# A change to a kernel

A Trainium2 kernel in raw Bass. Each change is traced through the code before it is run; then its result is given, and at the end why.

## The inputs

From the reference program:

~~~python
kernel_name = 'mk_gps_d1_gnn_r32_65b0d6'
~~~

The reference program's inputs, by name, type and shape:

~~~text
x: float32 [3125, 256]
src: int32 [53125]
dst: int32 [53125]
edge_weight: float32 [53125]
L0_gnn_W: float32 [256, 256]
L0_gnn_b: float32 [256]
L0_mix_Wqkv: float32 [768, 256]
L0_mix_ln1_g: float32 [256]
L0_mix_ln1_b: float32 [256]
L0_mix_W1: float32 [256, 256]
L0_mix_b1: float32 [256]
L0_mix_W2: float32 [256, 256]
L0_mix_b2: float32 [256]
L0_mix_ln2_g: float32 [256]
L0_mix_ln2_b: float32 [256]
L0_ffn_Wr: float32 [256, 8]
L0_ffn_br: float32 [8]
L0_ffn_W1: float32 [8, 256, 512]
L0_ffn_b1: float32 [8, 512]
L0_ffn_W2: float32 [8, 512, 256]
L0_ffn_b2: float32 [8, 256]
L0_ffn_gamma: float32 [256]
L0_ffn_beta: float32 [256]
~~~

## The kernel

This version passes the check below. Parts that the changes do not touch are left out, as marked.

~~~python
import concourse.bass as bass
from concourse import mybir
from contextlib import ExitStack, contextmanager
def gps_layer_program(nc, x, row, col, weight, gnn_wT, gnn_b, qkv_wT, ln1_g, ln1_b, mix_w1T, mix_b1,
                      mix_w2T, mix_b2, ln2_g, ln2_b, router_w, router_b, exp_w1, exp_b1, exp_w2, exp_b2,
                      ffn_g, ffn_b, out, xg_dram):
    f32, bf16, i32, u32 = mybir.dt.float32, mybir.dt.bfloat16, mybir.dt.int32, mybir.dt.uint32
    f32r = mybir.dt.float32r
    ALU, ACT, AX = mybir.AluOpType, mybir.ActivationFunctionType, mybir.AxisListType
    P = 128
    N, C = out.shape
    TILES = x.shape[0] // P
# ... lines 13 to 16 left out
    CC = C // P
# ... lines 18 to 22 left out
    EK = row.shape[1]
    GC = 13
    NG = EK // GC
    LC = 64
    assert NG * GC == EK and NG % 4 == 0 and TILES + GC + (TILES * (P - 1)) // P <= LC
    GS = 4
    SETS = NG // GS
    CH = GS * GC
    QS4, CQ = SETS // 2, 2 * CH
    assert CQ <= P and CH <= P // 2 and QS4 * TILES <= 512 and 2 * SETS * TILES + TILES <= 512 and NG // 2 * TILES <= 512
    HAND = 6
    HANDS = 3
    RC = HANDS * HAND
    ROUNDS = 2 * PAIRS
    COLS = -(-(EK + TILES - 1) // HAND) * HAND
    TAIL = COLS // HAND - ROUNDS * HANDS
    assert TAIL == 2 and COLS <= 512
    VE = P + HH
    NH = TOPK * FJ
    BLK = 2 * P
# ... lines 43 to 45 left out
    assert NBLK == PAIRS and NBLK % 2 == 0 and NH == 8
    ctx = ExitStack()
    with ctx:
        def sb(name, shape, dt=f32):
            return scope.enter_context(nc.sbuf_tensor(name, shape, dt))
        def sem(name):
            return ctx.enter_context(nc.semaphore(name))
# ... lines 53 to 59 left out
        RS = sb("RS", [P, TILES])
# ... lines 61 to 68 left out
        iota_c = sb("iota_c", [P, COLS])
# ... lines 70 to 73 left out
        zeros = sb("zeros", [P, P])
        RW = sb("RW", [P, CC, NE])
        RB = sb("RB", [1, NE])
        mhalf = sb("mhalf", [P, 1])
        scope = ctx.enter_context(ExitStack())
        until_ffn = scope
        XT = sb("XT", [P, CC, 2, P])
# ... lines 81 to 88 stand in the diff
        B1C = sb("B1C", [P, CC])
        iota_i = sb("iota_i", [P, COLS], i32)
# ... lines 91 to 101 stand in the diff
        EROW = sb("EROW", [P, EK], i32)
        ECOL = sb("ECOL", [P, EK], i32)
# ... lines 104 to 111 stand in the diff
        TMPI = sb("TMPI", [P, EK], i32)
        LANE = sb("LANE", [P, EK])
# ... lines 114 to 129 stand in the diff
        TCH = sb("TCH", [P, SETS, TILES])
        LINC = sb("LINC", [P, SETS, TILES])
        LOFF = sb("LOFF", [P, SETS, TILES])
        LREL = sb("LREL", [P, SETS, TILES])
# ... lines 134 to 140 stand in the diff
        LB = sb("LB", [P, NG, TILES])
        DCB = sb("DCB", [P, NG, TILES])
        NBI = sb("NBI", [P, TILES], i32)
        NBF = sb("NBF", [P, TILES])
        CBI = sb("CBI", [P, TILES])
        CB = sb("CB", [P, TILES])
# ... lines 147 to 164 stand in the diff
        NK = sb("NK", [P, 2, C])
        EXK = sb("EXK", [P, 2, C])
        KS = sb("KS", [P, 2, C])
        NQ = sb("NQ", [P, CC, 2 * P])
        QR = sb("QR", [P, CC, 2 * P])
# ... lines 170 to 212 left out
        W2H = sb("W2H", [P, NH, C], f32r)
        W2L = sb("W2L", [P, NH, C], f32r)
        HFH = [HFH0, sb("HFH1", [P, NH, BLK], f32r)]
        HFL = [HFL0, sb("HFL1", [P, NH, BLK], f32r)]
# ... lines 217 to 222 stand in the diff
        ones_ready = sem("ones_ready")
        pool_const = sem("pool_const")
        dve_const = sem("dve_const")
        stats_done = sem("stats_done")
# ... lines 227 to 238 left out
        oh_made = sem("oh_made")
# ... lines 240 to 251 left out
        rank_read = [sem(f"rank_read{s}") for s in range(2)]
# ... lines 253 to 255 left out
        lh_ready = sem("lh_ready")
        as_ready = sem("as_ready")
        ap_ready = sem("ap_ready")
        oi_ready = [sem(f"oi_ready{s}") for s in range(4)]
        grp_done = sem("grp_done")
        gs_ready = [sem(f"gs_ready{j}") for j in range(2)]
        oj_ready = [sem(f"oj_ready{j}") for j in range(2)]
        placed = [sem(f"placed{j}") for j in range(2)]
        lanes_ready = sem("lanes_ready")
# ... lines 265 to 327 left out
        w1_split = sem("w1_split")
        b2_ready = sem("b2_ready")
        res_ready = sem("res_ready")
        v3_ready = sem("v3_ready")
# ... lines 332 to 338 stand in the diff
        def toks(t, n=P):
            return bass.ds(t * P, n)
        X_PARTS = ((0, TILES // 2), (TILES // 2, TILES))
        BATCHES = ((0, 6), (6, 14), (14, 22), (22, TILES))
# ... lines 343 to 348 stand in the diff
            return next(n for n, (lo, hi) in enumerate(BATCHES) if lo <= t < hi)
        def with_block(b):
            return [t for t in (AHEAD + 2 * b, AHEAD + 2 * b + 1) if t < TILES]
        iota_ps, ew_ps = bank[4][:, 0:P], bank[5][:, 0:EK]
        def first_of(i):
            return isinstance(i, int) and i == 0
        def per_chunk(m, i, s, n):
            return m[:, bass.ds((4 * i + s) * GC, GC)].rearrange("p (k o) -> p k o", o=1).to_broadcast([P, GC, n])
        def per_row(n):
            return iota_ps[:, 0:n].rearrange("p (o m) -> p o m", o=1).to_broadcast([P, GC, n])
        class Chain:
            def __init__(self, eng, s):
                self.eng, self.s, self.n, self.local = eng, s, 0, 0
            def mark(self, ins):
                ins.then_inc(self.s, 1)
                self.n = self.n + 1
                self.local += 1
            def settle(self):
                self.eng.wait_ge(self.s, self.n)
            def link(self, ins):
                self.mark(ins)
                self.settle()
            @contextmanager
            def loop(self, trips, per, first=0):
                base = self.n
                with self.eng.Fori(first, first + trips) as i:
                    self.n, self.local = i * per + (base - first * per), 0
                    yield i
                    assert self.local == per, (self.local, per)
                self.n = base + trips * per
        @block.sync
        def _(sp):
            sp.dma_start(EROW[:, :], row).then_inc(e_in, 16)
            sp.dma_start(ECOL[:, :], col).then_inc(e_in, 16)
            sp.dma_start(EW[:, :], weight).then_inc(e_in, 16)
            for n, (lo, hi) in enumerate(X_PARTS):
                sp.dma_start(X[:, lo * C:hi * C].rearrange("p (t c) -> p t c", c=C),
# ... lines 386 to 393 stand in the diff
                             (FG, ffn_g), (FB, ffn_b), (GNB[:, :], gnn_b)):
                sp.dma_start(dst, src.to_broadcast([P, C])).then_inc(w_in, 16)
            sp.dma_start(B1C[:, :], mix_b1).then_inc(w_in, 16)
            sp.dma_start(RW[:, :, :], router_w.rearrange("(c p) o -> p c o", p=P)).then_inc(w_in, 16)
            sp.dma_start(RB[:, :], router_b).then_inc(w_in, 16)
            def store_xg(h, q, n=2):
                for s in range(n):
                    sp.wait_ge(xg_evac[s], 2 * h + (q + 1))
                sp.dma_start(xg_dram[bass.ds((4 * h + 2 * q) * P, n * P), :].rearrange("(t p) c -> p t c", p=P),
                             XGS[:, q, 0:n, :]).then_inc(xg_out[q], 16)
            with sp.Fori(0, PAIRS // 2) as h:
                store_xg(h, 0)
# ... lines 406 to 411 stand in the diff
                sp.dma_start(FW1A[:, e, :, :], exp_w1[e, :, :].rearrange("(c p) f -> p c f", p=P)).then_inc(up_in, 16)
            sp.wait_ge(topi_ready, 1)
            chosen = [sp.value_load(RI[0:1, e:e + 1], min_val=0, max_val=NE - 1) for e in range(TOPK)]
            for e, v in enumerate(chosen):
                sp.dma_start(FW2[:, e * FJ:(e + 1) * FJ, :], exp_w2[bass.ds(v, 1), :, :].rearrange("e (j p) d -> p (e j) d", p=P)).then_inc(down_in, 16)
            for e, v in enumerate(chosen):
                sp.dma_start(FB2[:, e, :], exp_b2[bass.ds(v, 1), :].to_broadcast([P, C])).then_inc(b2_in, 16)
            def store_out(b, s, rows=P):
                sp.wait_ge(yo_ready[s], b + 1)
                sp.dma_start(out[bass.ds((2 * b + s) * P, rows), :], YO[0:rows, s, :]).then_inc(out_done[s], 16)
            with sp.Fori(0, NBLK) as b:
# ... lines 423 to 425 left out
            for s in range(2):
                sp.wait_ge(out_done[s], 16 * (NBLK + (s == 0)))
        @block.gpsimd
        def _(pool):
            chain = Chain(pool, pool_step)
            chain.mark(pool.iota(iota_i[:, :], pattern=[[1, COLS]], base=0, channel_multiplier=0))
            chain.mark(pool.iota(local_i[:, :], pattern=[[0, 1]], base=0, channel_multiplier=1))
            chain.settle()
# ... lines 434 to 436 left out
            for m in (ident, ones, zeros, before_me, hmask):
                chain.mark(pool.memset(m[:, :], 0.0 if m.name in ("ident", "zeros") else 1.0))
# ... lines 439 to 443 left out
            chain.settle()
# ... lines 445 to 457 left out
            for h in range(2):
# ... lines 459 to 461 left out
                for kind in range(2):
                    for u in range(2):
                        groups = TRI[:, 2 * (kind + 1) + h, u * P // 2:u * P // 2 + CH].rearrange("p (j k) -> p j k", k=GC)
                        chain.mark(pool.affine_select(out=groups, in_=groups, compare_op=ALU.is_ge, fill=0.0,
                                                      base=h * CH + kind * GC - 1, pattern=[[GC, GS], [0, GC]],
                                                      channel_multiplier=-1))
            chain.settle()
            pool.tensor_copy(iota_c[:, :], iota_i[:, :]).then_inc(pool_const, 1)
            def rank_table(n):
                pool.tensor_tensor(MT[:, n, :, :], TP[:, n, :].rearrange("p (b o) -> p b o", o=1).to_broadcast([P, TILES, GC]),
                                   MK[:, :].rearrange("p (o k) -> p o k", o=1).to_broadcast([P, TILES, GC]), ALU.mult).then_inc(m_ready, 1)
# ... lines 473 to 478 stand in the diff
                pool.tensor_tensor(EE[0:P // 2, n, :, :, :],
                                   m[0:P // 2, :, :].rearrange("p s (o b) -> p s o b", o=1).to_broadcast([P // 2, SETS, GS, TILES]),
                                   first_chunk, ALU.mult).then_inc(ee_ready, 1)
            pool.wait_ge(w_in, WEIGHTS_IN)
            chain.link(pool.tensor_tensor(L2B, L2B, GNB[:, :], ALU.add))
            for t in range(TILES):
                pool.wait_ge(xn_ready, t + 1)
                pool.tensor_tensor(X[:, tile(t)], X[:, tile(t)], L2B, ALU.add).then_inc(x_biased, 1)
            def columns_and_rows(i):
                for s in range(4):
# ... lines 489 to 495 stand in the diff
            def gather(c):
                r, at = divmod(c, RC)
                k = at % HAND
                if r and k % 2 == 0:
                    pair = (c - RC) // 2
                    pool.wait_ge(chunk_mm[pair % 2], pair // 2 + 1)
                pool.indirect_dma_start(RING[:, at, :], None, xg_dram,
                                        bass.IndirectOffsetOnAxis(ap=SIX[:, c:c + 1], axis=0)
                                        ).then_inc(gathered[at // HAND], 16)
# ... lines 505 to 507 left out
            for c in range(COLS):
# ... lines 509 to 521 left out
                residuals(t)
                rstd3(t - 2, t % 2)
            rstd3(TILES - 2, 1)
            rstd3(TILES - 1, 0)
        @block.scalar
        def _(act):
            act.wait_ge(pool_const, 1)
            act.activation(warm[0:1, 0:1], eps_ln[0:1, 0:1], ACT.Sqrt)
            act.wait_ge(counted, 1)
            act.copy(CNT[0:CQ, :, :], bank[6][0:CQ, 0:QS4 * TILES].rearrange("p (s b) -> p s b", b=TILES)).then_inc(cnt_ready, 1)
            act.wait_ge(aggr_done, 1)
            act.activation(SD[:, :], MV[:, :, 1], ACT.Sqrt, bias=eps_ln[:, 0:1]).then_inc(std_ready, 1)
            act.wait_ge(rstd_ready, 1)
            def normalise(t):
                act.activation(XN[:, tile(t)], X[:, tile(t)], ACT.Identity, bias=NM[:, t:t + 1],
                               scale=RS[:, t:t + 1]).then_inc(xn_ready, 1)
            def xg_evacuate(t):
# ... lines 539 to 542 left out
                act.copy(XGS[:, q, s, :], bank[1 + s][:, 0:C]).then_inc(xg_evac[s], 1)
            def xg_tile(t):
# ... lines 545 to 547 left out
                act.copy(XT[:, :, s, :], bank[3 * s][:, 0:C].rearrange("p (c n) -> p c n", n=P)).then_inc(xt_ready[s], 1)
# ... lines 549 to 554 left out
            for t in range(TILES):
                xg_tile(t)
                if t == LB_AFTER:
                    for n in range(2):
                        act.wait_ge(el_done, n + 1)
                        act.copy(LB[:, n * NG // 2:(n + 1) * NG // 2, :],
                                 bank[6 + n][:, 0:NG // 2 * TILES].rearrange("p (g b) -> p g b", b=TILES)).then_inc(lb_ready, 1)
            xg_evacuate(TILES - 2)
# ... lines 563 to 572 stand in the diff
                act.activation(OI[:, s, :, :], LD[:, :, :], ACT.Relu, scale=-1.0, bias=ones[:, 0:1]).then_inc(oi_ready[s], 1)
            def evacuate(i, j):
                act.wait_ge(placed[j], i)
                for u in range(2):
                    s = 2 * j + u
                    act.wait_ge(grp_done, 4 * i + (s + 1))
# ... lines 579 to 592 stand in the diff
                act.wait_ge(g_done[s], PAIRS + (s == 0))
            def loop_a(i, slots):
                m = len(slots)
                act.wait_ge(a_tp, i + 1)
                if i:
                    act.wait_ge(q_done, i)
                act.copy(XT[:, :, 0:m, :], bank[0][:, 0:m * C].rearrange("p (s c n) -> p c s n", c=CC, n=P)).then_inc(a_xt, 1)
# ... lines 600 to 602 left out
                for s in slots:
                    act.wait_ge(kv_done[s], i + 1)
                    nk = act.activation(NK[:, s, :], bank[2 + s][:, 0:C], ACT.Relu, scale=-1.0)
# ... lines 606 to 608 left out
                    act.copy(VX[:, s, :, 0:P], bank[2 + s][:, C:2 * C].rearrange("p (c n) -> p c n", n=P))
                act.wait_ge(nk_ready, i + 1)
                act.activation(EXK[:, 0:m, :], NK[:, 0:m, :], ACT.Exp, scale=-1.0).then_inc(ek_ready, 1)
# ... lines 612 to 616 left out
                act.activation(NQ[:, :, 0:n], q, ACT.Relu, scale=-1.0).then_inc(nq_ready, 1)
                act.activation(QR[:, :, 0:n], q, ACT.Relu)
                act.wait_ge(nq_ready, i + 1)
                act.activation(EQ[:, :, 0:n], NQ[:, :, 0:n], ACT.Exp, scale=-1.0).then_inc(eq_ready, 1)
# ... lines 621 to 626 left out
            def b_normalise(i, slots):
# ... lines 628 to 630 left out
                for s in slots:
                    ins = act.activation(XS[:, s, :], TX[:, s, :], ACT.Identity, bias=NM2[:, s:s + 1],
                                         scale=RS2[:, 0, s:s + 1])
                ins.then_inc(x1_ready, 1)
            def b_hidden(i, slots):
# ... lines 636 to 640 left out
                for c in range(CC):
                    ins = act.activation(XT[:, c, 0:len(slots), :], turned[:, :, c, :], ACT.Identity,
                                         bias=L1B[:, c:c + 1], scale=L1G[:, c:c + 1])
# ... lines 644 to 670 left out
            def ffn_deviation(n):
                lo, hi = BATCHES[n]
                act.wait_ge(f_var, n + 1)
                act.activation(SD[:, lo:hi], MV[:, lo:hi, 1], ACT.Sqrt, bias=eps_ln[:, 0:1]).then_inc(f_sd, 1)
            def ffn_normalise(ts):
                for t in ts:
                    act.wait_ge(f_rstd, batch_of(t) + 1)
                    act.activation(XN[:, tile(t)], X[:, tile(t)], ACT.Identity, bias=NM[:, t:t + 1],
                                   scale=RS[:, t:t + 1]).then_inc(f_xn, 1)
            def ffn_high(ts):
                for t in ts:
                    act.wait_ge(f_tp, t + 1)
                    act.copy(QH[:, :, toks(t)], turned_tile(t).rearrange("p (c n) -> p c n", n=P)).then_inc(f_qh, 1)
# ... lines 684 to 721 left out
        def _(dve):
# ... lines 723 to 740 left out
            def tile_statistics(t, done):
                V.bn_stats(ST[:, bass.ds(t * 6, 6)], X[:, tile(t)]).then_inc(done, 1)
# ... lines 743 to 750 left out
            dve.wait_ge(e_in, 48)
            chain.link(V.tensor_scalar(EBI[:, :], EROW[:, :], 7, None, ALU.arith_shift_right))
            chain.link(V.tensor_copy(EBF[:, :], EBI[:, :]))
            for b in range(TILES):
                V.tensor_scalar(OH[:, b, :], EBF[:, :], iota[:, b:b + 1], None, ALU.is_equal).then_inc(oh_made, 1)
            for n, (lo, hi) in enumerate(X_PARTS):
                dve.wait_ge(x_in[n], 16)
                for t in range(lo, hi):
# ... lines 759 to 761 left out
            chain.settle()
# ... lines 763 to 765 left out
            NQ01 = 2 * SETS * TILES
            dve.wait_ge(prefix_done, 1)
            chain.mark(V.tensor_copy(flat2(F01I), bank[4][:, 0:NQ01]))
            chain.mark(V.tensor_scalar(NBF[:, :], bank[4][:, NQ01:NQ01 + TILES], float(P - 1), None, ALU.add))
            chain.settle()
            dve.wait_ge(std_ready, 1)
            chain.link(V.reciprocal(RS[:, :], SD[:, :]))
            V.scalar_tensor_tensor(out=NM[:, :], in0=MV[:, :, 0], scalar=-1.0, in1=RS[:, :],
                                   op0=ALU.mult, op1=ALU.mult).then_inc(rstd_ready, 1)
            chain.mark(V.tensor_scalar(flat2(F01I), flat2(F01I), 7, None, ALU.arith_shift_right))
            chain.mark(V.tensor_copy(NBI[:, :], NBF[:, :]))
            chain.settle()
            chain.mark(V.tensor_copy(flat2(F01), flat2(F01I)))
            chain.mark(V.tensor_scalar(NBI[:, :], NBI[:, :], 7, None, ALU.arith_shift_right))
            chain.settle()
# ... lines 781 to 783 left out
            chain.settle()
            chain.mark(V.tensor_tensor_scan(flat(LINC), flat(RS8), flat(TCH), 0.0, ALU.mult, ALU.add))
            chain.mark(V.tensor_tensor_scan(CBI[:, :], ones[:, 0:TILES], NBF[:, :], 0.0, ALU.mult, ALU.add))
            chain.settle()
            chain.mark(V.tensor_tensor(flat(LOFF), flat(LINC), flat(TCH), ALU.subtract))
            chain.mark(V.tensor_tensor(CB[:, :], CBI[:, :], NBF[:, :], ALU.subtract))
            chain.settle()
            chain.mark(V.tensor_tensor(flat(LREL), flat(LOFF), F0, ALU.subtract))
            chain.mark(V.tensor_tensor(CBD[:, :], CB[:, :], ident[:, 0:TILES], ALU.mult))
            chain.settle()
            chain.mark(V.scalar_tensor_tensor(out=flat(S0), in0=flat(LREL), scalar=float(P), in1=bank[7][:, 0:SETS * TILES],
                                              op0=ALU.mult, op1=ALU.add))
            chain.mark(V.tensor_reduce(CBP[:, :], CBD[:, :], AX.X, ALU.add))
            chain.settle()
            chain.link(V.tensor_copy(flat(S0I), flat(S0)))
            for half, mask in ((0, P - 1), (1, (LC - 1) * P)):
                rows = flat(S0I)[half * P // 2:(half + 1) * P // 2, :]
                chain.mark(V.tensor_scalar(rows, rows, mask, None, ALU.bitwise_and))
            chain.settle()
            V.tensor_copy(flat(TP), flat(S0I)).then_inc(tp_ready, 1)
            V.tensor_scalar(CMP[:, :], iota_c[:, :], CBP[:, 0:1], None, ALU.is_ge).then_inc(bid_cmp, 1)
            chain.link(V.tensor_tensor(DC[:, :, :], CB[:, :].rearrange("p (o b) -> p o b", o=1).to_broadcast([P, SETS, TILES]),
# ... lines 806 to 815 stand in the diff
                    dve.wait_ge(lb_ready, n + 1)
                    dve.wait_ge(ed_done, n + 1)
                    part = slice(n * half, (n + 1) * half)
                    V.scalar_tensor_tensor(out=DCB[:, part, :].rearrange("p g b -> p (g b)"),
                                           in0=LB[:, part, :].rearrange("p g b -> p (g b)"), scalar=local_p[:, 0:1],
                                           in1=bank[6 + n][:, 0:half * TILES], op0=ALU.is_le, op1=ALU.mult).then_inc(ed_read, 1)
# ... lines 822 to 824 left out
                for u in range(2):
                    of_u = JMAP[u * LC:(u + 1) * LC, :].rearrange("p (g u) -> p g u", u=2)[:, :, u]
                    chain.mark(V.tensor_copy(JPAIR[u * LC:(u + 1) * LC, :], of_u))
                chain.settle()
            def column_buckets():
                dve.wait_ge(bid_sum, 1)
                whole = ROUNDS * RC
                chain.link(V.tensor_scalar(BID[0:1, 0:ROUNDS, 0:RC], bank[6][0:1, 0:whole].rearrange("p (r c) -> p r c", c=RC),
                                           -1.0, float(C), ALU.add, ALU.mult))
                V.tensor_scalar(BID[0:1, ROUNDS, 0:COLS - whole], bank[6][0:1, whole:COLS],
                                -1.0, float(C), ALU.add, ALU.mult).then_inc(bid_ready, 1)
                dve.wait_ge(bid_ready, 1)
            def slot_rank(g):
                at = lambda s: bass.ds((2 * g + s) * GC, GC)
                so_far = chain.n
                for s in range(2):
# ... lines 841 to 888 stand in the diff
            dve.wait_ge(table_done, 1)
            chain.mark(V.tensor_copy(SW[:, :], bank[6][:, 0:COLS]))
            chain.link(V.tensor_copy(SPI[:, :], bank[7][:, 0:COLS]))
            chain.mark(V.tensor_scalar(SLI[:, :], SPI[:, :], P - 1, None, ALU.bitwise_and))
            V.tensor_scalar(SIX[:, :], SPI[:, :], 7, None, ALU.arith_shift_right).then_inc(slots_ready, 1)
            chain.settle()
            chain.link(V.tensor_copy(SLO[:, :], SLI[:, :]))
            def targets(r, cols=RC):
                _, base = nc.values_load_multi_w_load_instructions(
                    BID[0:1, bass.ds(r, 1), 0:cols].rearrange("p a c -> p (a c)"), engines=[mybir.EngineType.DVE],
                    min_val=0, max_val=(TILES - 1) * C,
                    skip_runtime_bounds_check_because="BID counts the buckets whose first column is at or before the "
                    "column, less one: the first bucket starts at column 0, so it lies in 0 .. TILES - 1, times C")
                return base
            def select(t, k):
                at = bass.ds(t * HAND + k, 1)
                ins = V.tensor_scalar(SEL[:, t % 2, k, :], iota[:, :], SLO[:, at], SW[:, at], ALU.is_equal, ALU.mult)
                if k == HAND - 1:
                    ins.then_inc(sel_ready, 1)
            def add(base, c):
                pair, half = divmod(c, 2)
                if half == 0:
                    dve.wait_ge(chunk_mm[pair % 2], pair // 2 + 1)
                if c:
                    dve.wait_ge(x_added, c)
                xt = X[:, bass.ds(base[c % RC], C)]
                V.tensor_tensor(xt, bank[6 + pair % 2][:, half * C:(half + 1) * C], xt, ALU.add).then_inc(x_added, 1)
            def hand(base, r, h, ks=range(HAND)):
                t = r * HANDS + h
                for k in ks:
                    add(base, t * HAND + k)
                    if t + 2 < COLS // HAND:
# ... lines 921 to 960 left out
            def b_attend(i, slots):
# ... lines 962 to 965 left out
                ps = lambda s: bank[1 + s][:, 0:CC * VE].rearrange("p (c n) -> p c n", n=VE)
# ... lines 967 to 978 left out
            def b_x1(i, slots):
# ... lines 980 to 982 left out
                V.scalar_tensor_tensor(out=NM2[:, 0:n], in0=MV2[:, 0, 0:n, 0], scalar=-1.0, in1=RS2[:, 0, 0:n],
                                       op0=ALU.mult, op1=ALU.mult).then_inc(nm1, 1)
# ... lines 985 to 1035 left out
            def batch_variance(n):
                lo, hi = BATCHES[n]
                dve.wait_ge(f_stats, hi)
                mean_and_variance(lo, hi).then_inc(f_var, 1)
            def batch_rstd(n):
                lo, hi = BATCHES[n]
                dve.wait_ge(f_sd, n + 1)
                chain.link(V.reciprocal(RS[:, lo:hi], SD[:, lo:hi]))
                V.scalar_tensor_tensor(out=NM[:, lo:hi], in0=MV[:, lo:hi, 0], scalar=-1.0, in1=RS[:, lo:hi],
                                       op0=ALU.mult, op1=ALU.mult).then_inc(f_rstd, 1)
# ... lines 1046 to 1072 left out
            V.tensor_scalar(MEANR[:, :], bank[4][0:1, 0:C], 1.0 / N, None, ALU.mult).then_inc(mean_ready, 1)
# ... lines 1074 to 1129 left out
            def mix_b2():
                dve.wait_ge(b2_in, 16 * TOPK)
                chain.link(V.tensor_scalar(B2C[:, :], FB2[:, 0, :], WB[:, 0:1], None, ALU.mult))
                V.scalar_tensor_tensor(out=B2C[:, :], in0=FB2[:, 1, :], scalar=WB[:, 1:2], in1=B2C[:, :],
                                       op0=ALU.mult, op1=ALU.add).then_inc(b2_ready, 1)
# ... lines 1135 to 1149 left out
            def out_norm(b, s):
# ... lines 1151 to 1155 left out
                V.scalar_tensor_tensor(out=YO[:, s, :], in0=YN[:, s, :], scalar=RS3[:, s:s + 1], in1=X[:, tile(2 * b + s)],
                                       op0=ALU.mult, op1=ALU.add).then_inc(yo_ready[s], 1)
# ... lines 1158 to 1184 left out
        def _(pe):
# ... lines 1186 to 1190 left out
            NQ01 = 2 * SETS * TILES
# ... lines 1192 to 1194 left out
            T.matmul(bank[7][:, 0:SETS * TILES], zerosb[0:CQ, :], any_row(SETS * TILES), start=True, stop=False)
            for b in range(TILES):
                pe.wait_ge(oh_made, b + 1)
                for s in range(QS4):
                    ins = T.matmul(bank[6][0:CQ, s * TILES + b:s * TILES + b + 1], OH[:, b, s * CQ:(s + 1) * CQ], onesb[:, 0:1],
# ... lines 1200 to 1217 left out
            of_sets = bank[7][:, 0:SETS * TILES].rearrange("p (s h b) -> p h s b", h=2, b=TILES)
            of_groups = bank[4][:, 0:2 * SETS * TILES].rearrange("p (n s h b) -> p n h s b", n=2, h=2, b=TILES)
# ... lines 1220 to 1226 left out
            for s in range(QS4 - 1):
                lo, n = 2 * (s + 1), SETS - 2 * (s + 1)
                sets = CNT[0:CQ, s:s + 1, :].to_broadcast([CQ, n, TILES])
                for kind in range(2):
                    at = (kind * SETS + lo) * TILES
                    T.matmul(bank[4][:, at:at + n * TILES], onesb[0:CQ, :], sets, **add)
                T.matmul(bank[7][:, lo * TILES:SETS * TILES], onesb[0:CQ, :], sets, **add)
            T.matmul(bank[4][:, 0:NQ01 + TILES], zerosb[0:CQ, :], any_row(NQ01 + TILES), start=False, stop=True)
            T.matmul(bank[7][:, 0:SETS * TILES], zerosb[0:CQ, :], any_row(SETS * TILES), start=False, stop=True).then_inc(prefix_done, 1)
            def rank(g):
                pe.wait_ge(m_ready, 2 * g // GS + 1)
                for s in range(2):
# ... lines 1239 to 1245 stand in the diff
                pe.wait_ge(ee_ready, n + 1)
                for half in range(2):
                    if n:
                        pe.wait_ge(lb_ready, half + 1)
                    T.matmul(bank[6 + half][:, 0:NG // 2 * TILES], ones[0:P // 2, :],
                             EE[0:P // 2, n, half * SETS // 2:(half + 1) * SETS // 2, :, :].rearrange("p s j b -> p (s j b)"),
                             start=True, stop=True).then_inc(done, 1)
            def bucket_of_columns():
                pe.wait_ge(bid_cmp, 1)
                pe.wait_ge(ed_read, 2)
                T.matmul(bank[6][0:1, 0:COLS], ones[0:TILES, 0:1], CMP[0:TILES, :], start=True, stop=True).then_inc(bid_sum, 1)
# ... lines 1257 to 1259 left out
            ranked = 0
            for t in range(TILES):
                xg_tile(t)
                if t == EL_AFTER:
                    spread(0, el_done)
                if t == ED_AFTER:
# ... lines 1266 to 1282 stand in the diff
                for k in range(GC):
                    ins = T.matmul(bank[s][:, 0:P], AS[:, s, k, :], OI[:, s, k, :], start=(k == 0), stop=(k == GC - 1))
                ins.then_inc(grp_done, 1)
            def place(i, j):
                pe.wait_ge(gs_ready[j], i + 1)
# ... lines 1288 to 1302 stand in the diff
            T.matmul(bank[6][:, 0:COLS], zeros[:, :], iota_c[:, :], start=False, stop=True)
            T.matmul(bank[7][:, 0:COLS], zeros[:, :], iota_c[:, :], start=False, stop=True).then_inc(table_done, 1)
            def hand(r, h, js=range(HAND // 2)):
                t = r * HANDS + h
                for j in js:
                    pair = t * (HAND // 2) + j
# ... lines 1309 to 1311 left out
                    if pair >= 2:
                        pe.wait_ge(x_added, 2 * (pair - 1))
                    for u in range(2):
                        k = 2 * j + u
                        ins = T.matmul(bank[6 + pair % 2][:, u * C:(u + 1) * C], SEL[:, t % 2, k, :], RING[:, h * HAND + k, :],
                                       start=True, stop=True)
                    ins.then_inc(chunk_mm[pair % 2], 1)
            pe.wait_ge(w_in, WEIGHTS_IN)
            pe.wait_ge(slots_ready, 1)
            T.matmul(bank[4][:, 0:CC * VE], zeros[:, :], iota_c[:, 0:CC * VE], start=True, stop=False)
# ... lines 1322 to 1362 left out
            T.matmul(bank[4][:, 0:CC * VE], zeros[:, :], iota_c[:, 0:CC * VE], start=False, stop=True).then_inc(kv_summed, 1)
# ... lines 1364 to 1380 left out
            def b_hidden(i, slots):
# ... lines 1382 to 1385 left out
                for h in range(CC):
                    for c in range(CC):
                        ins = T.matmul(bank[5][:, h * 2 * P:h * 2 * P + n], W1[:, c, h * P:(h + 1) * P],
                                       XT[:, c, 0:len(slots), :], start=(c == 0), stop=(c == CC - 1))
                ins.then_inc(h_done, 1)
            def b_project(i, slots):
# ... lines 1392 to 1394 left out
                for s in slots:
                    for h in range(CC):
                        T.matmul(bank[3 + s][:, 0:C], HS[:, h, s, :], W2[:, h, :], start=(h == 0), stop=False)
                    for c in range(CC):
# ... lines 1399 to 1404 stand in the diff
            b_transpose(0, (0, 1))
            b_hidden(0, (0, 1))
            def b_step(i, following):
                r = i + PAIRS
# ... lines 1409 to 1432 left out
            def scaled_sum(n):
                lo, hi = BATCHES[n]
                pe.wait_ge(f_rstd, n + 1)
                for t in range(lo, hi):
                    rows = P if t < TILES - 1 else LAST
                    T.matmul(bank[4][0:1, 0:C], RS[0:rows, t:t + 1], X[0:rows, tile(t)], start=(t == 0), stop=False)
            def stay_busy(into, times):
                for _ in range(times):
                    T.matmul(into[:, 0:COLS], zeros[:, :], iota_c[:, :], start=True, stop=True)
# ... lines 1442 to 1465 left out
            def up(b, n, width):
                s = n % UPS
                e, j = divmod(n, FJ)
                f, at = slice(j * P, (j + 1) * P), bass.ds(b * BLK, width)
# ... lines 1470 to 1548 left out
~~~

## The check

Each version is built for the chip and then run in the instruction-level simulator with its race detector on. The run must end, and the outputs must be finite and agree with the reference within bounds. A version can fail by a data race, a semaphore race, a deadlock, NaN or inf, wrong values, a read of memory that it has not written, or a refusal by the build. The simulator fills memory that was never written with NaN and refuses most reads of bytes that still belong to an earlier tile.

## Change 1, to the kernel above

~~~diff
--- before.py
+++ after.py
@@ -81,8 +81,6 @@
         XGS = sb("XGS", [P, 2, 2, C])
         QKVW = sb("QKVW", [P, CC, 3 * C])
         GW = sb("GW", [P, CC, C])
-        W1 = sb("W1", [P, CC, C])
-        W2 = sb("W2", [P, CC, C])
         L1G = sb("L1G", [P, CC])
         L1B = sb("L1B", [P, CC])
         GNB = sb("GNB", [P, C])
@@ -91,11 +89,6 @@
         local_p = sb("local_p", [P, 1])
         local_i = sb("local_i", [P, 1], i32)
         hmask = sb("hmask", [P, VE])
-        SW = sb("SW", [P, COLS])
-        SPI = sb("SPI", [P, COLS], i32)
-        SLI = sb("SLI", [P, COLS], i32)
-        SLO = sb("SLO", [P, COLS])
-        SIX = sb("SIX", [P, COLS], i32)
         BID = sb("BID", [1, ROUNDS + 1, -(-RC // 4) * 4], i32)
         VX = sb("VX", [P, 2, CC, VE])
         scope = ctx.enter_context(ExitStack())
@@ -104,8 +97,6 @@
         EW = sb("EW", [P, EK])
         EBI = sb("EBI", [P, EK], i32)
         EBF = sb("EBF", [P, EK], bf16)
-        ELO = sb("ELO", [P, EK], i32)
-        EPCI = sb("EPCI", [P, EK], i32)
         EPC = sb("EPC", [P, EK])
         SLOT = sb("SLOT", [P, EK])
         SLOTI = EBI
@@ -114,16 +105,23 @@
         LCOL = sb("LCOL", [P, EK])
         JMAP = sb("JMAP", [P, NG])
         JPAIR = sb("JPAIR", [P, NG // 2])
+        OH = sb("OH", [P, TILES, EK], bf16)
+        MT = sb("MT", [P, SETS, TILES, GC], bf16)
+        SELJ = sb("SELJ", [P, GS, P], bf16)
+        PRD = sb("PRD", [P, 2, TILES, GC])
+        LH = sb("LH", [P, 4, GC, LC])
+        OI = sb("OI", [P, 4, GC, P])
+        GSW = sb("GSW", [P, 2, P])
+        GSP = sb("GSP", [P, 2, P])
+        OJ = sb("OJ", [P, 2, COLS])
         sort_scope = scope
         scope = ctx.enter_context(ExitStack())
-        OH = sb("OH", [P, TILES, EK], bf16)
         CNT = sb("CNT", [P, QS4, TILES], bf16)
         TRI = sb("TRI", [P, 6, P], bf16)
         PLACE = sb("PLACE", [P, GS, GC])
         MKF = sb("MKF", [P, GC])
         MK = sb("MK", [P, GC], bf16)
         J1 = sb("J1", [P, GS])
-        SELJ = sb("SELJ", [P, GS, P], bf16)
         RS8 = sb("RS8", [P, SETS, TILES])
         F01I = sb("F01I", [P, 2, SETS, TILES], i32)
         F01 = sb("F01", [P, 2, SETS, TILES])
@@ -134,7 +132,6 @@
         S0 = sb("S0", [P, SETS, TILES])
         S0I = sb("S0I", [P, SETS, TILES], i32)
         TP = sb("TP", [P, SETS, TILES], bf16)
-        MT = sb("MT", [P, SETS, TILES, GC], bf16)
         DC = sb("DC", [P, SETS, TILES])
         DD = sb("DD", [P, SETS, TILES])
         EE = sb("EE", [P, 2, SETS, GS, TILES])
@@ -147,18 +144,19 @@
         CBD = sb("CBD", [P, TILES])
         CBP = sb("CBP", [P, 1])
         CMP = sb("CMP", [P, COLS])
-        PRD = sb("PRD", [P, 2, TILES, GC])
         scope.close()
         scope = sort_scope
-        LH = sb("LH", [P, 4, GC, LC])
         AS = sb("AS", [P, 4, GC, P])
-        OI = sb("OI", [P, 4, GC, P])
         LD = sb("LD", [P, GC, P])
-        GSW = sb("GSW", [P, 2, P])
-        GSP = sb("GSP", [P, 2, P])
-        OJ = sb("OJ", [P, 2, COLS])
         scope.close()
         scope = until_ffn
+        SW = sb("SW", [P, COLS])
+        SPI = sb("SPI", [P, COLS], i32)
+        SLI = sb("SLI", [P, COLS], i32)
+        SLO = sb("SLO", [P, COLS])
+        SIX = sb("SIX", [P, COLS], i32)
+        W1 = sb("W1", [P, CC, C])
+        W2 = sb("W2", [P, CC, C])
         QT = sb("QT", [P, CC, TILES * P])
         RING = sb("RING", [P, RC, C])
         SEL = sb("SEL", [P, 2, HAND, P])
@@ -217,6 +215,8 @@
         bank = [ctx.enter_context(nc.psum_tensor(f"bank{n}", [P, 512], f32)) for n in range(8)]
         x_in = [sem(f"x_in{n}") for n in range(2)]
         w_in = sem("w_in")
+        w12_in = sem("w12_in")
+        epc_ready = sem("epc_ready")
         gw_in = sem("gw_in")
         e_in = sem("e_in")
         iota_ready = sem("iota_ready")
@@ -332,7 +332,7 @@
         rs3_ready = sem("rs3_ready")
         yo_ready = [sem(f"yo_ready{s}") for s in range(2)]
         out_done = [sem(f"out_done{s}") for s in range(2)]
-        WEIGHTS_IN = 16 * 14
+        WEIGHTS_IN = 16 * 12
         block = ctx.enter_context(nc.Block())
         def tile(t):
             return bass.ds(t * C, C)
@@ -343,6 +343,11 @@
         AHEAD = 8
         EL_AFTER, LB_AFTER, ED_AFTER, COLUMNS_AT, BID_AFTER, BID_AT = 7, 9, 11, 9, 17, 13
         RANKS_PER_TILE = (2, 3)
+        EARLY_RANKS = 12
+        EARLY_STEPS = EARLY_RANKS // 2
+        assert 4 * EARLY_STEPS == 2 * EARLY_RANKS
+        def rank_bank(g, s):
+            return bank[(4 if g < EARLY_RANKS else 6) + s]
         def turned_tile(t):
             return bank[t if t < 4 else 6 + t % 2][:, 0:C]
         def batch_of(t):
@@ -386,8 +391,6 @@
                              x[lo * P:hi * P, :].rearrange("(t p) c -> p t c", p=P)).then_inc(x_in[n], 16)
             sp.dma_start(GW[:, :, :], gnn_wT.rearrange("(c p) o -> p c o", p=P)).then_inc(gw_in, 16)
             sp.dma_start(QKVW[:, :, :], qkv_wT.rearrange("(c p) o -> p c o", p=P)).then_inc(w_in, 16)
-            sp.dma_start(W1[:, :, :], mix_w1T.rearrange("(c p) o -> p c o", p=P)).then_inc(w_in, 16)
-            sp.dma_start(W2[:, :, :], mix_w2T.rearrange("(c p) o -> p c o", p=P)).then_inc(w_in, 16)
             sp.dma_start(L1G[:, :], ln1_g).then_inc(w_in, 16)
             sp.dma_start(L1B[:, :], ln1_b).then_inc(w_in, 16)
             for dst, src in ((B2R, mix_b2), (L2G, ln2_g), (L2B, ln2_b),
@@ -406,6 +409,8 @@
                 store_xg(h, 1)
             store_xg(PAIRS // 2, 0, n=1)
             sp.wait_ge(slots_ready, 1)
+            sp.dma_start(W1[:, :, :], mix_w1T.rearrange("(c p) o -> p c o", p=P)).then_inc(w12_in, 16)
+            sp.dma_start(W2[:, :, :], mix_w2T.rearrange("(c p) o -> p c o", p=P)).then_inc(w12_in, 16)
             sp.dma_start(FB1A[:, :, :], exp_b1.rearrange("e p j -> p e j")).then_inc(up_in, 16)
             for e in range(NE):
                 sp.wait_ge(chunk_mm[0], (e + 1) * (RC // 2))
@@ -473,6 +478,10 @@
             pool.wait_ge(tp_ready, 1)
             for n in range(SETS):
                 rank_table(n)
+            chain.link(pool.scalar_tensor_tensor(out=EPC[:, :], in0=ECOL[:, :], scalar=float(P), in1=EROW[:, :],
+                                                 op0=ALU.mult, op1=ALU.add))
+            pool.scalar_tensor_tensor(out=EPC[:, :], in0=EBI[:, :], scalar=-float(P), in1=EPC[:, :],
+                                      op0=ALU.mult, op1=ALU.add).then_inc(epc_ready, 1)
             pool.wait_ge(dd_ready, 1)
             first_chunk = PLACE[0:P // 2, :, 0:1].rearrange("p (o j) k -> p o j k", o=1).to_broadcast([P // 2, SETS, GS, TILES])
             for n, m in enumerate((LOFF, DD)):
@@ -489,7 +498,11 @@
                     pool.wait_ge(lh_ready, 4 * i + (s + 1))
                     if not first_of(i):
                         pool.wait_ge(grp_done, 4 * i + (s - 3))
-                    pool.tensor_tensor(AS[:, s, :, LC:2 * LC], LH[:, s, :, :], per_chunk(EPC, i, s, LC), ALU.mult).then_inc(ap_ready, 1)
+                    columns = pool.tensor_tensor(AS[:, s, :, LC:2 * LC], LH[:, s, :, :], per_chunk(EPC, i, s, LC), ALU.mult)
+                    if s % 2:
+                        columns = pool.tensor_tensor(AS[:, s, :, 0:LC], LH[:, s, :, :], per_chunk(EW, i, s, LC), ALU.mult)
+                    columns.then_inc(ap_ready, 1)
+            pool.wait_ge(epc_ready, 1)
             columns_and_rows(0)
             with pool.Fori(1, NG // 4) as i:
                 columns_and_rows(i)
@@ -563,10 +576,10 @@
             xg_evacuate(TILES - 1)
             chain = Chain(act, act_step)
             act.wait_ge(lanes_ready, 1)
-            def lanes(i, s):
+            def lanes(i, s, other):
                 if not first_of(i):
                     act.wait_ge(grp_done, 4 * i + (s - 3))
-                act.wait_ge(oi_ready[2 - s], i + s // 2)
+                act.wait_ge(oi_ready[other], i + s // 2)
                 for k in range(GC):
                     ins = act.activation(LD[:, k, :], iota[:, :], ACT.Abs, scale=-1.0, bias=LANE[:, bass.ds((4 * i + s) * GC + k, 1)])
                 chain.link(ins)
@@ -579,14 +592,18 @@
                     act.copy(GSW[u * LC:(u + 1) * LC, j, :], bank[s][0:LC, 0:P])
                     ins = act.copy(GSP[u * LC:(u + 1) * LC, j, :], bank[s][LC:2 * LC, 0:P])
                 ins.then_inc(gs_ready[j], 1)
-            def sort_step(i, before=True):
-                lanes(i, 0)
-                if before:
-                    evacuate(i - 1, 1)
-                lanes(i, 2)
+            def sort_step(i):
+                lanes(i, 0, 2)
+                evacuate(i - 1, 1)
+                lanes(i, 2, 0)
                 evacuate(i, 0)
-            sort_step(0, before=False)
-            with chain.loop(NG // 4 - 1, 2, first=1) as i:
+            lanes(0, 1, 2)
+            lanes(0, 2, 1)
+            evacuate(0, 0)
+            with chain.loop(EARLY_STEPS - 1, 2, first=1) as i:
+                sort_step(i)
+            act.wait_ge(lanes_ready, 2)
+            with chain.loop(NG // 4 - EARLY_STEPS, 2, first=EARLY_STEPS) as i:
                 sort_step(i)
             evacuate(NG // 4 - 1, 1)
             for s in range(2):
@@ -806,10 +823,6 @@
                                        LREL[:, :, :], ALU.subtract))
             V.tensor_tensor(DD[:, :, 1:TILES], DC[:, :, 1:TILES], DC[:, :, 0:TILES - 1], ALU.subtract)
             V.tensor_copy(DD[:, :, 0:1], DC[:, :, 0:1]).then_inc(dd_ready, 1)
-            chain.mark(V.tensor_scalar(ELO[:, :], EROW[:, :], P - 1, None, ALU.bitwise_and))
-            chain.link(V.tensor_scalar(EPCI[:, :], ECOL[:, :], 7, None, ALU.arith_shift_left))
-            chain.link(V.tensor_tensor(TMPI[:, :], EPCI[:, :], ELO[:, :], ALU.bitwise_or))
-            chain.link(V.tensor_copy(EPC[:, :], TMPI[:, :]))
             def group_columns():
                 half = NG // 2
                 for n in range(2):
@@ -841,48 +854,71 @@
                     dve.wait_ge(rank_done[s], g + 1)
                     if g:
                         dve.wait_ge(dve_step, so_far - 1 + s)
-                    V.tensor_tensor(PRD[:, s, :, :], bank[4 + s][:, 0:TILES * GC].rearrange("p (b k) -> p b k", k=GC),
+                    V.tensor_tensor(PRD[:, s, :, :], rank_bank(g, s)[:, 0:TILES * GC].rearrange("p (b k) -> p b k", k=GC),
                                     OH[:, :, at(s)], ALU.mult).then_inc(rank_read[s], 1)
                 for s in range(2):
                     dve.wait_ge(rank_read[s], g + 1)
                     chain.mark(V.tensor_reduce(SLOT[:, at(s)], PRD[:, s, :, :].rearrange("p b k -> p k b"), AX.X, ALU.add))
-            for g in range(NG // 2):
+            def slots_of(lo, hi):
+                at = slice(lo * GC, hi * GC)
+                chain.settle()
+                chain.link(V.tensor_copy(SLOTI[:, at], SLOT[:, at]))
+                chain.mark(V.tensor_scalar(TMPI[:, at], SLOTI[:, at], 7, None, ALU.arith_shift_right))
+                chain.mark(V.tensor_scalar(SLOTI[:, at], SLOTI[:, at], P - 1, None, ALU.bitwise_and))
+                chain.settle()
+                chain.mark(V.tensor_copy(LCOL[:, at], TMPI[:, at]))
+                V.tensor_copy(LANE[:, at], SLOTI[:, at]).then_inc(lanes_ready, 1)
+                chain.settle()
+            def local_columns(i, s):
+                if not first_of(i):
+                    dve.wait_ge(ap_ready, 4 * i + (s - 3))
+                    if s % 2 == 0:
+                        dve.wait_ge(as_ready, 2 * i + (s // 2 - 1))
+                V.tensor_tensor(LH[:, s, :, :], per_row(LC), per_chunk(LCOL, i, s, LC), ALU.is_equal).then_inc(lh_ready, 1)
+            def edge_lanes(i, s):
+                if not first_of(i):
+                    dve.wait_ge(grp_done, 4 * i + (s - 3))
+                V.tensor_tensor(OI[:, s, :, :], per_row(P), per_chunk(LANE, i, s, P), ALU.is_equal).then_inc(oi_ready[s], 1)
+            def edge_weights(i, s):
+                dve.wait_ge(lh_ready, 4 * i + (s + 1))
+                if not first_of(i):
+                    dve.wait_ge(grp_done, 4 * i + (s - 3))
+                V.tensor_tensor(AS[:, s, :, 0:LC], LH[:, s, :, :], per_chunk(ew_ps, i, s, LC), ALU.mult).then_inc(as_ready, 1)
+            def pair_columns(i, j):
+                dve.wait_ge(placed[j], i)
+                V.tensor_scalar(OJ[:, j, :], iota_c[:, :], JPAIR[:, bass.ds(2 * i + j, 1)], None, ALU.is_equal).then_inc(oj_ready[j], 1)
+            def pair_operands(i, j):
+                for s in (2 * j, 2 * j + 1):
+                    local_columns(i, s)
+                edge_lanes(i, 2 * j + 1)
+                edge_weights(i, 2 * j)
+                pair_columns(i, j)
+            for g in range(EARLY_RANKS):
                 if g == COLUMNS_AT:
                     group_columns()
                 if g == BID_AT:
                     column_buckets()
                 slot_rank(g)
-            chain.settle()
-            chain.link(V.tensor_copy(SLOTI[:, :], SLOT[:, :]))
-            chain.mark(V.tensor_scalar(TMPI[:, :], SLOTI[:, :], 7, None, ALU.arith_shift_right))
-            chain.mark(V.tensor_scalar(SLOTI[:, :], SLOTI[:, :], P - 1, None, ALU.bitwise_and))
-            chain.settle()
             chain.mark(V.tensor_copy(iota_ps, iota[:, :]))
             chain.mark(V.tensor_copy(ew_ps, EW[:, :]))
-            chain.mark(V.tensor_copy(LCOL[:, :], TMPI[:, :]))
-            V.tensor_copy(LANE[:, :], SLOTI[:, :]).then_inc(lanes_ready, 1)
-            chain.settle()
+            dve.wait_ge(epc_ready, 1)
+            slots_of(0, 2 * EARLY_RANKS)
             dve.wait_ge(lanes_ready, 1)
-            def pair_operands(i, j):
-                pair = (2 * j, 2 * j + 1)
-                for s in pair:
-                    if not first_of(i):
-                        dve.wait_ge(ap_ready, 4 * i + (s - 3))
-                    if not first_of(i):
-                        dve.wait_ge(as_ready, 4 * i + (s - 3))
-                    V.tensor_tensor(LH[:, s, :, :], per_row(LC), per_chunk(LCOL, i, s, LC), ALU.is_equal).then_inc(lh_ready, 1)
-                for s in reversed(pair):
-                    if not first_of(i):
-                        dve.wait_ge(grp_done, 4 * i + (s - 3))
-                    if s == pair[1]:
-                        V.tensor_tensor(OI[:, s, :, :], per_row(P), per_chunk(LANE, i, s, P), ALU.is_equal).then_inc(oi_ready[s], 1)
-                for s in pair:
-                    dve.wait_ge(lh_ready, 4 * i + (s + 1))
-                    V.tensor_tensor(AS[:, s, :, 0:LC], LH[:, s, :, :], per_chunk(ew_ps, i, s, LC), ALU.mult).then_inc(as_ready, 1)
-                dve.wait_ge(placed[j], i)
-                V.tensor_scalar(OJ[:, j, :], iota_c[:, :], JPAIR[:, bass.ds(2 * i + j, 1)], None, ALU.is_equal).then_inc(oj_ready[j], 1)
-            pair_operands(0, 0)
-            pair_operands(0, 1)
+            local_columns(0, 0)
+            edge_lanes(0, 0)
+            edge_weights(0, 0)
+            local_columns(0, 1)
+            slot_rank(EARLY_RANKS)
+            local_columns(0, 2)
+            local_columns(0, 3)
+            edge_weights(0, 2)
+            edge_lanes(0, 3)
+            pair_columns(0, 0)
+            for g in range(EARLY_RANKS + 1, NG // 2):
+                slot_rank(g)
+            slots_of(2 * EARLY_RANKS, NG)
+            pair_columns(0, 1)
+            dve.wait_ge(lanes_ready, 2)
             with dve.Fori(1, NG // 4) as i:
                 pair_operands(i, 0)
                 pair_operands(i, 1)
@@ -1239,7 +1275,7 @@
                     G = 2 * g + s
                     if g:
                         pe.wait_ge(rank_read[s], g)
-                    ps = bank[4 + s][:, 0:TILES * GC]
+                    ps = rank_bank(g, s)[:, 0:TILES * GC]
                     T.matmul(ps, before_me[:, :], OH[:, :, G * GC:(G + 1) * GC], start=True, stop=False)
                     T.matmul(ps, SELJ[:, G % GS, :], MT[:, G // GS, :, :], start=False, stop=True).then_inc(rank_done[s], 1)
             def spread(n, done):
@@ -1266,17 +1302,13 @@
                     spread(1, ed_done)
                 if t == BID_AFTER:
                     bucket_of_columns()
-                while ranked < min(NG // 2, RANKS_PER_TILE[0] * (t + 1) // RANKS_PER_TILE[1]):
+                while ranked < min(EARLY_RANKS, RANKS_PER_TILE[0] * (t + 1) // RANKS_PER_TILE[1]):
                     rank(ranked)
                     ranked += 1
-            while ranked < NG // 2:
-                rank(ranked)
-                ranked += 1
             pe.wait_ge(bid_ready, 1)
-            T.matmul(bank[6][:, 0:COLS], zeros[:, :], iota_c[:, :], start=True, stop=False)
-            T.matmul(bank[7][:, 0:COLS], zeros[:, :], iota_c[:, :], start=True, stop=False)
             def group(i, s):
-                pe.wait_ge(as_ready, 4 * i + (s + 1))
+                if s % 2 == 0:
+                    pe.wait_ge(as_ready, 2 * i + (s // 2 + 1))
                 pe.wait_ge(ap_ready, 4 * i + (s + 1))
                 pe.wait_ge(oi_ready[s], i + 1)
                 pe.wait_ge(gs_ready[s // 2], i)
@@ -1288,15 +1320,22 @@
                 pe.wait_ge(oj_ready[j], i + 1)
                 T.matmul(bank[6][:, 0:COLS], GSW[:, j, :], OJ[:, j, :], start=False, stop=False, skip_group_check=True)
                 T.matmul(bank[7][:, 0:COLS], GSP[:, j, :], OJ[:, j, :], start=False, stop=False, skip_group_check=True).then_inc(placed[j], 1)
-            def sort_step(i, before=True):
+            def sort_step(i):
                 group(i, 0)
                 group(i, 1)
-                if before:
-                    place(i - 1, 1)
+                place(i - 1, 1)
                 group(i, 2)
                 group(i, 3)
                 place(i, 0)
-            sort_step(0, before=False)
+            rank(EARLY_RANKS)
+            for s in range(4):
+                group(0, s)
+                if EARLY_RANKS + 1 + s < NG // 2:
+                    rank(EARLY_RANKS + 1 + s)
+            for s in range(2):
+                pe.wait_ge(rank_read[s], NG // 2)
+                T.matmul(bank[6 + s][:, 0:COLS], zeros[:, :], iota_c[:, :], start=True, stop=False)
+            place(0, 0)
             with pe.Fori(1, NG // 4) as i:
                 sort_step(i)
             place(NG // 4 - 1, 1)
@@ -1399,6 +1438,7 @@
                         T.matmul(bank[3 + s][:, c * P:(c + 1) * P], XT[:, c, s, :], ident[:, :], start=False, stop=False, skip_group_check=True)
                     ins = T.matmul(bank[3 + s][:, 0:C], ones[0:1, :], B2R[0:1, :], start=False, stop=True)
                 ins.then_inc(y_done, 1)
+            pe.wait_ge(w12_in, 32)
             b_attend(0, (0, 1))
             hand(PAIRS, 2)
             b_attend(1, (0, 1))
~~~

### Trace

1. Hunks in order.
- W1, W2 and SW, SPI, SLI, SLO, SIX leave the early area. They are redeclared after the sort scope closes, over its bytes.
- ELO and EPCI are dropped. OH, MT, SELJ and PRD move into the sort scope, and LH, OI, GSW, GSP and OJ, already in it, move ahead of the inner scope. AS and LD stay over the inner scope (CNT to CMP).
- New semaphores are `w12_in` and `epc_ready`. WEIGHTS_IN goes from 16*14 to 16*12.
- New are EARLY_RANKS = 12, EARLY_STEPS = 6 and `rank_bank`: banks 4/5 for g < 12, then 6/7.
- SP loads W1 and W2 after `slots_ready`.
- Pool computes EPC, and writes AS columns 0:LC for odd s.
- ACT's `lanes` takes `other`; its loop is split at EARLY_STEPS around `lanes_ready` 2.
- DVE loses the EPC arithmetic. The rank loop becomes `range(EARLY_RANKS)`, then mixed first operands, then g = 13 upward. `slots_of` runs twice.
- PE uses `rank_bank`, ranks g = 0..11 inside the tile loop and the rest among `group(0, s)`, and opens banks 6/7 later. It waits for `w12_in` before the second phase.

2. Weights. Two DMAs left `w_in`, so 14 becomes 12. W1 and W2 post 16 each on `w12_in`, and `pe.wait_ge(w12_in, 32)` takes the full total, so both have landed. It stands before `b_hidden(0, (0, 1))`, the first printed reader of W1.

3. EPC value. The old form is (col << 7) | (row & 127). The new one is col*128 + row - 128*(row >> 7), with EBI = row >> 7 from the DVE shift. These are equal, and exact in fp32 below 2^24. EPC stays in SBUF, so Pool may touch it. The second instruction reads EPC after `chain.link` settles the first. Whether Pool takes this op with int32 inputs the Trainium skill does not say; nothing printed contradicts it.

4. Who orders Pool's reads of EROW, ECOL, EW and EBI? Pool waits for `tp_ready`; DVE posts it after `dve.wait_ge(e_in, 48)` and after the linked write of EBI. SLOTI is EBI, so does DVE overwrite it too soon? `dve.wait_ge(epc_ready, 1)` stands directly before `slots_of(0, 2 * EARLY_RANKS)`. That closes it.

5. AS and LH counts. `as_ready` now rises twice per i, at s = 0 and 2. PE's even groups wait for 2i + s//2 + 1: at i = 0, 1 then 2; at i = 1, 3 then 4. For odd s, the Pool increment sits on the second multiply. Each Q7 core takes its instructions in order and completion needs all cores, so the first has finished as well. LH rewrite at i = 1: s = 0 waits `ap_ready` 1 and `as_ready` 1; s = 1 waits `ap_ready` 2; s = 2 waits 3 and 2; s = 3 waits 4. Every reader of LH[s] is covered. AS rewrite waits for `grp_done` 4i+s-3, which is 1 at i = 1, s = 0: group(0,0) done.

6. ACT lanes. At i = 0 DVE makes OI 0 and 3, and ACT makes 1 and 2. `lanes(0, 1, 2)` waits `oi_ready[2]` for 0; `lanes(0, 2, 1)` waits `oi_ready[1]` for 0 + 1, supplied by the previous call. In the loop, `lanes(i, 0, 2)` waits i, already reached; `lanes(i, 2, 0)` waits `oi_ready[0]` for i+1, just posted. No stall here.

7. Early use of overlaid bytes. AS[0] lies over CNT, TRI and neighbours. DVE writes it after `rank_done` 12. PE issues rank(11) when 2*(t+1)//3 reaches 12, at t = 17, after both spreads. ACT's LD writes come after `xg_tile` of all tiles, the last of whose matmuls PE issues after `bucket_of_columns` at t = 17. CMP is therefore read before that.

8. Rank counts. PE's tile loop is capped by `min(EARLY_RANKS, ...)`, so g = 0..11 are ranked. DVE's first loop is:
`for g in range(EARLY_RANKS):` with `if g == COLUMNS_AT: group_columns()` and `if g == BID_AT: column_buckets()`.
The constants line is unchanged: COLUMNS_AT is 9 and BID_AT is 13. Trips: g = 0 does slot_rank(0); g = 9 calls `group_columns()`, then slot_rank(9); g = 11 is the last trip. The value 13 never occurs. Is `column_buckets()` called elsewhere? After the loop come the two PSUM copies, `slots_of`, the operands, `slot_rank(EARLY_RANKS)`, and then `for g in range(EARLY_RANKS + 1, NG // 2): slot_rank(g)`. That loop does pass g = 13, but its body is only `slot_rank(g)`. So the function is defined and never run in the sort phase.

9. Who else raises `bid_ready`? The only printed increment is in `column_buckets`, on the BID tail write. In the old code `range(NG // 2)` passed 13 and served it. PE still holds `pe.wait_ge(bid_ready, 1)` directly after the tile loop, before `rank(EARLY_RANKS)`. The left-out DVE lines after the sort come behind `dve.wait_ge(table_done, 1)`, which PE posts only past that wait, so no call there could help.

10. What stalls. PE sits at `bid_ready` 1 with the value 0. DVE reaches `slot_rank(12)` after local_columns(0,1), and waits for `rank_done[0]` 13, which stays at 12. Pool finishes s = 0 and 1 and waits for `lh_ready` 3, with the value 2. ACT, after `lanes(0, 2, 1)`, waits in `evacuate(0, 0)` for `grp_done` 1. SP waits for `slots_ready`. No engine can move.

11. Remaining places, briefly. Bank 6/7 reuse by late ranks would follow `ed_read` and `bid_sum`, and the opening zero matmuls wait for `rank_read[s]` NG // 2. Those lines are never reached. SW and SIX over EROW and its neighbours come only after `table_done`. The space total cannot be formed, since many declarations are left out.

12. Weighing. The missing call starves PE on every schedule, and no race was found before that point. The residual doubt is a build refusal of the Pool op or of space. The forecast is a hang at PE's wait on `bid_ready`.

Verdict before the run: it deadlocks (chance of passing: 3 in 100).

### Result

The version was refused by the build.

~~~text
ValueError: I-252: Engine Pool is invalid for TensorScalarPtr instruction. Must be DVE. A scalar_tensor_tensor runs only on the Vector engine (DVE), and the compiler refuses the program. Use nc.vector.scalar_tensor_tensor
  line 1586, in kernel: gps_layer_program(nc, *args)
  line 433, in gps_layer_program: @block.gpsimd
  line 481, in _: chain.link(pool.scalar_tensor_tensor(out=EPC[:, :], in0=ECOL[:, :], scalar=float(P), in1=EROW[:, :],
~~~

## Trying a fix

The message refuses `scalar_tensor_tensor` on Pool: only DVE takes it. Its line 481 is the first EPC instruction that the change added to the Pool block. The next statement, scaling EBI by `-float(P)`, repeats the slip. Step 3 left this choice of engine open. EPC still has to equal col*128 + row - 128*(row >> 7), with the first result settled and `epc_ready` raised once. Both instructions therefore move to DVE, at the place of the removed EPC arithmetic; ELO and EPCI stay dropped, and Pool keeps its odd AS multiplies. The refusal also hides the stall of steps 8 to 10. BID_AT becomes 11, the last trip of `range(EARLY_RANKS)`: PE issues `bucket_of_columns` at t = 17, just before rank 11, so DVE may wait there for `bid_sum`.

~~~diff
--- before.py
+++ after.py
@@ -342,5 +342,5 @@
         BATCHES = ((0, 6), (6, 14), (14, 22), (22, TILES))
         AHEAD = 8
-        EL_AFTER, LB_AFTER, ED_AFTER, COLUMNS_AT, BID_AFTER, BID_AT = 7, 9, 11, 9, 17, 13
+        EL_AFTER, LB_AFTER, ED_AFTER, COLUMNS_AT, BID_AFTER, BID_AT = 7, 9, 11, 9, 17, 11
         RANKS_PER_TILE = (2, 3)
         EARLY_RANKS = 12
@@ -479,8 +479,4 @@
             for n in range(SETS):
                 rank_table(n)
-            chain.link(pool.scalar_tensor_tensor(out=EPC[:, :], in0=ECOL[:, :], scalar=float(P), in1=EROW[:, :],
-                                                 op0=ALU.mult, op1=ALU.add))
-            pool.scalar_tensor_tensor(out=EPC[:, :], in0=EBI[:, :], scalar=-float(P), in1=EPC[:, :],
-                                      op0=ALU.mult, op1=ALU.add).then_inc(epc_ready, 1)
             pool.wait_ge(dd_ready, 1)
             first_chunk = PLACE[0:P // 2, :, 0:1].rearrange("p (o j) k -> p o j k", o=1).to_broadcast([P // 2, SETS, GS, TILES])
@@ -824,4 +820,8 @@
             V.tensor_tensor(DD[:, :, 1:TILES], DC[:, :, 1:TILES], DC[:, :, 0:TILES - 1], ALU.subtract)
             V.tensor_copy(DD[:, :, 0:1], DC[:, :, 0:1]).then_inc(dd_ready, 1)
+            chain.link(V.scalar_tensor_tensor(out=EPC[:, :], in0=ECOL[:, :], scalar=float(P), in1=EROW[:, :],
+                                              op0=ALU.mult, op1=ALU.add))
+            V.scalar_tensor_tensor(out=EPC[:, :], in0=EBI[:, :], scalar=-float(P), in1=EPC[:, :],
+                                   op0=ALU.mult, op1=ALU.add).then_inc(epc_ready, 1)
             def group_columns():
                 half = NG // 2
~~~

DVE accepts the operation, and its link orders the two EPC writes. The increment still precedes the reuse of EBI and Pool's EPC reads. At g = 11, `column_buckets` needs only `bid_sum`, which PE posts after ranks 0 to 10 and `ed_read` 2, so no cycle appears and `bid_ready` is raised before rank 12 overwrites bank 6. Mixed int32 and fp32 inputs, the space total and races over the overlaid bytes remain risks, yet a pass is the likelier outcome. Chance of passing: 77 in 100.

The patched version passed the check.

The run confirms that the patched version builds, ends and passes; it was not run on a chip. The patch cures the fault. It gives up EPC on Pool: DVE issues two instructions for it, where it had four before the change. The `BID_AT` edit was not tested alone, so the hang rests on the printed code. By the printed code, a call of `column_buckets()` directly after the early loop, before `slot_rank(EARLY_RANKS)`, would serve too; it was not run.

## Why change 1 failed

The deciding rule comes from the message: this instruction form exists on the Vector engine alone, so buffers, dtypes and arithmetic play no part. Before the change the EPC arithmetic stood in the DVE block, in forms issued through `V`. A second rule decides the hidden fault: where an engine waits for a semaphore to rise, the increments that it counts must lie on a path that runs. The old loop over `range(NG // 2)` reached 13 and so ran `column_buckets()`.

On a chip. The build refuses this version, so no program exists and nothing reaches a chip.

The trace in hindsight. Step 3 closed its check of the Pool instruction with "nothing printed contradicts it", and so on the absence of a rule. It asked about int32 inputs, but not whether Pool has `scalar_tensor_tensor` at all. The printed code gave a strong hint: every other printed `scalar_tensor_tensor` is issued as `V.scalar_tensor_tensor`. The printed Pool block otherwise uses `iota`, `memset`, `affine_select`, `tensor_copy`, `tensor_tensor` and the indirect DMA. Step 12 named a Pool refusal as residual doubt, but ranked it below a fault that only a built program can meet.

Steps 8 to 10 name a second fault, and by the printed code it is real. No run met it: the failing version was never built, and the patched version no longer has it, since its `BID_AT` lies inside the early range.

To carry over. When a change moves arithmetic to another engine, check first that this engine accepts that instruction form, before checking values and waits; a `scalar_tensor_tensor` on Pool is refused by the build. When a loop's range is cut, check every index constant tested inside it against the new bound.
